# A change to a kernel

A Trainium2 kernel in Tile. Each change is traced through the code before it is run; then its result is given, and at the end why.

## The inputs

From the reference program:

~~~python
kernel_name = 'mk_sandwich_d1_jaxref_r2_b403cd'
_drawn_inputs = setup_inputs
def setup_inputs(seed: int=0):
    np.random.seed(seed)
    _w = jnp.asarray
    def _L0_attn_setup():
        import jax, jax.numpy as jnp
        import numpy as np
        H = 16
        W = 64
        NEG = -1000000000.0
        def _neighborhood(t, nb):
            tp = jnp.pad(t, ((0, 0), (W, W), (0, 0), (0, 0)))
            idx = jnp.arange(nb)[:, None] * W + jnp.arange(3 * W)[None, :]
            return tp[:, idx]
        key = jax.random.key(seed)
        k0, k1, k2 = jax.random.split(key, 3)
        B, N, C = (2, 2048, 512)
        x = jax.random.normal(k0, (B, N, C), dtype=jnp.float32)
        w_qkv = jax.random.normal(k1, (C, 3 * C), dtype=jnp.float32) * 0.02
        w_out = jax.random.normal(k2, (C, C), dtype=jnp.float32) * 0.02
        b_out = jnp.zeros((C,), dtype=jnp.float32)
        return {'x': x, 'w_qkv': w_qkv, 'w_out': w_out, 'b_out': b_out}
    _L0_attn_in = _L0_attn_setup()
    def _L0_ffn_setup():
        import jax, jax.numpy as jnp
        import numpy as np
        B, N, D = (4, 1024, 512)
        SPARSITY = 0.01
        key = jax.random.key(seed)
        k1, k2, k3 = jax.random.split(key, 3)
        x = jax.random.normal(k1, (B, N, D), dtype=jnp.float32)
        spatial = jax.random.normal(k2, (D, D), dtype=jnp.float32) * 0.02
        freq = jnp.fft.fft(spatial, axis=-1)
        k = int(D * SPARSITY)
        mag = jnp.abs(freq)
        kth = jax.lax.top_k(mag, k)[0][:, -1:]
        w_sparse = jnp.where(mag >= kth, freq, 0.0 + 0j)
        bias = jax.random.normal(k3, (D,), dtype=jnp.float32) * 0.01
        return {'x': x, 'w_freq_real': jnp.real(w_sparse).astype(jnp.float32), 'w_freq_imag': jnp.imag(w_sparse).astype(jnp.float32), 'bias': bias}
    _L0_ffn_in = _L0_ffn_setup()
    _d = {'L0_attn_x': _L0_attn_in['x'], 'L0_attn_w_qkv': _L0_attn_in['w_qkv'], 'L0_attn_w_out': _L0_attn_in['w_out'], 'L0_attn_b_out': _L0_attn_in['b_out'], 'L0_ffn_w_freq_real': _L0_ffn_in['w_freq_real'], 'L0_ffn_w_freq_imag': _L0_ffn_in['w_freq_imag'], 'L0_ffn_bias': _L0_ffn_in['bias']}
    _x0 = _d['L0_attn_x']
    _d['L0_attn_x'] = jax.random.normal(jax.random.fold_in(jax.random.key(seed), 1), (2, 8192, 512), dtype=_x0.dtype)
    del _x0
    return _d
def setup_inputs(seed=0):
    import zlib
    import numpy as np
    out = dict(_drawn_inputs(seed))
    spreads = {'L0_attn_b_out': (0.0, 0.1)}
    factors = {'L0_ffn_bias': 8.0}
    for name, (base, spread) in spreads.items():
        noise = np.random.default_rng([zlib.crc32(name.encode()), seed]).standard_normal(out[name].shape)
        drawn = base * np.exp(spread * noise) if base else spread * noise
        out[name] = jnp.asarray(drawn.astype(out[name].dtype))
    for name, factor in factors.items():
        out[name] = (out[name] * factor).astype(out[name].dtype)
    return out
~~~

## The kernel

This version passes the check below.

~~~python
import math
from collections import defaultdict
from contextlib import ExitStack
import numpy as np
import concourse.bass as bass
import concourse.tile as tile
from concourse import mybir
from concourse.masks import make_identity
from concourse._compat import with_exitstack
F32 = mybir.dt.float32
F32R = mybir.dt.float32r
AF = mybir.ActivationFunctionType
ALU = mybir.AluOpType
AX = mybir.AxisListType
P = 128
H = 16
W = 64
HALF = W // 2
EPS = 1e-5
MASKED = -1e30
LOWEST = -3e38
TB = 512
NB = TB // P
WIN = P + W
ROWS = 100
@with_exitstack
def kernel_body(
    ctx: ExitStack,
    tc: tile.TileContext,
    x: bass.AP,
    w_qkv: bass.AP,
    w_out: bass.AP,
    b_out: bass.AP,
    w_real: bass.AP,
    w_imag: bass.AP,
    f_bias: bass.AP,
    dft: bass.AP,
    masks: bass.AP,
    spread: bass.AP,
    fold: bass.AP,
    out: bass.AP,
):
    nc = tc.nc
    B, N, C = x.shape
    DH = C // H
    KC = C // P
    R = P // DH
    NCHUNK = N // TB
    NG = N // W
    SCALE = DH**-0.5
    K0 = NG
    KW = NG + TB + W
    const = ctx.enter_context(tc.tile_pool(name="const", bufs=1))
    dram = ctx.enter_context(tc.tile_pool(name="dram", bufs=1, space=bass.MemoryType.DRAM))
    ident = const.tile([P, P], F32, name="ident")
    make_identity(nc, ident)
    identr = const.tile([P, P], F32R, name="identr")
    nc.vector.tensor_copy(identr, ident)
    neghalf = const.tile([P, NB], F32, name="neghalf")
    nc.gpsimd.memset(neghalf, -0.5)
    qkd = [[dram.tile([4, P, N], F32, name=f"qkd_{b}_{c}") for c in range(KC)] for b in range(B)]
    kgd = [dram.tile([KC, 2, P, NG], F32, name=f"kgd_{b}") for b in range(B)]
    vd = [dram.tile([N, C], F32, name=f"vd_{b}") for b in range(B)]
    attd = [dram.tile([KC, P, N], F32, name=f"attd_{b}") for b in range(B)]
    wfd = dram.tile([C, C], F32, name="wfd")
    def passes(ps, pairs):
        terms = []
        for (wh, wl), (mh, ml) in pairs:
            terms += [(wh, mh), (wh, ml), (wl, mh)]
        for i, (w, m) in enumerate(terms):
            nc.tensor.matmul(ps, w, m, start=(i == 0), stop=(i == len(terms) - 1))
    def mean_rstd(pool, mv, n, name):
        r = pool.tile([P, NB], F32, tag="rstd", name=f"rstd_{name}", bufs=6)
        nc.gpsimd.tensor_scalar_add(r[:, :n], mv[:, :, 1], EPS)
        nc.gpsimd.tensor_tensor(r[:, :n], r[:, :n], neghalf[:, :n], ALU.pow)
        return r
    def stats(pool, mv, src, name):
        bs = pool.tile([P, 6], F32, tag="bs", name=f"bs_{name}", bufs=4)
        nc.vector.bn_stats(bs, src)
        nc.vector.bn_aggr(mv, bs)
    order = [(b, n) for b in range(B) for n in range(NCHUNK)]
    with ExitStack() as cx:
        wp = cx.enter_context(tc.tile_pool(name="wp", bufs=1))
        ld = cx.enter_context(tc.tile_pool(name="ld", bufs=2))
        ps_t = cx.enter_context(tc.tile_pool(name="ps_t", bufs=2, space=bass.MemoryType.PSUM))
        ps_m = cx.enter_context(tc.tile_pool(name="ps_m", bufs=6, space=bass.MemoryType.PSUM))
        wh = wp.tile([P, KC, 3 * C], F32R, name="wh")
        wl = wp.tile([P, KC, 3 * C], F32R, name="wl")
        xs = {}
        def load_x(k):
            if k < len(order):
                b, n = order[k]
                t = ld.tile([P, NB, C], F32, tag="x", name=f"x_{k}")
                nc.sync.dma_start(
                    out=t, in_=x[b, n * TB : (n + 1) * TB, :].rearrange("(j p) c -> p j c", p=P)
                )
                xs[k] = t
        with tc.tile_pool(name="setup", bufs=1) as sp:
            def split_of(src, shape, name, tag=None, bufs=1):
                hi = sp.tile(shape, F32R, tag=f"{tag or name}h", name=f"{name}_h", bufs=bufs)
                lo = sp.tile(shape, F32R, tag=f"{tag or name}l", name=f"{name}_l", bufs=bufs)
                nc.scalar.copy(hi, src)
                nc.vector.tensor_tensor(lo, src, hi, ALU.subtract)
                return hi, lo
            def loaded(src, name):
                hi = sp.tile([P, KC, C], F32R, name=f"{name}_h")
                lo = sp.tile([P, KC, C], F32R, name=f"{name}_l")
                for kc in range(KC):
                    t = sp.tile([P, C], F32, tag="raw", name=f"{name}_{kc}", bufs=4)
                    nc.sync.dma_start(out=t, in_=src[kc * P : (kc + 1) * P, :])
                    nc.scalar.copy(hi[:, kc], t)
                    nc.vector.tensor_tensor(lo[:, kc], t, hi[:, kc], ALU.subtract)
                return hi, lo
            wr = loaded(w_real, "wr")
            cs = loaded(dft[0], "cs")
            wi = loaded(w_imag, "wi")
            sn = loaded(dft[1], "sn")
            load_x(0)
            for kc in range(KC):
                for i in range(3):
                    cols = slice(i * C, (i + 1) * C)
                    t = sp.tile([P, C], F32, tag="raw", name=f"w_{kc}_{i}", bufs=4)
                    nc.sync.dma_start(out=t, in_=w_qkv[kc * P : (kc + 1) * P, cols])
                    nc.scalar.copy(wh[:, kc, cols], t)
                    nc.vector.tensor_tensor(wl[:, kc, cols], t, wh[:, kc, cols], ALU.subtract)
            load_x(1)
            def product(ps, terms):
                passes(
                    ps,
                    [
                        ((a[0][:, k, cols], a[1][:, k, cols]), (f[0][:, k], f[1][:, k]))
                        for a, f, cols in terms
                        for k in range(KC)
                    ],
                )
            aT = [sp.tile([P, KC, C], F32R, name=f"aT_{i}") for i in range(2)]
            bT = [sp.tile([P, KC, C], F32R, name=f"bT_{i}") for i in range(2)]
            for oc in range(KC):
                cols = slice(oc * P, (oc + 1) * P)
                pa = ps_m.tile([P, C], F32, tag="mm", name=f"pa_{oc}")
                product(pa, [(wr, cs, cols), (wi, sn, cols)])
                nc.scalar.copy(aT[0][:, oc], pa)
                nc.vector.tensor_tensor(aT[1][:, oc], pa, aT[0][:, oc], ALU.subtract)
                pb = ps_m.tile([P, C], F32, tag="mm", name=f"pb_{oc}")
                product(pb, [(wi, cs, cols)])
                pc = ps_m.tile([P, C], F32, tag="mm", name=f"pc_{oc}")
                product(pc, [(wr, sn, cols)])
                b1 = sp.tile([P, C], F32, tag="raw", name=f"b1_{oc}", bufs=4)
                nc.scalar.copy(b1, pb)
                b2 = sp.tile([P, C], F32, tag="raw", name=f"b2_{oc}", bufs=4)
                nc.vector.tensor_tensor(b2, pc, b1, ALU.subtract)
                nc.scalar.copy(bT[0][:, oc], b2)
                nc.vector.tensor_tensor(bT[1][:, oc], b2, bT[0][:, oc], ALU.subtract)
            for dc in range(KC):
                cols = slice(dc * P, (dc + 1) * P)
                pm = ps_m.tile([P, C], F32, tag="mm", name=f"pm_{dc}")
                product(pm, [(aT, cs, cols), (bT, sn, cols)])
                m = sp.tile([P, C], F32, tag="raw", name=f"m_{dc}", bufs=4)
                nc.scalar.mul(m, pm, 1.0 / C)
                nc.sync.dma_start(out=wfd[dc * P : (dc + 1) * P, :], in_=m)
        wk = cx.enter_context(tc.tile_pool(name="wk", bufs=2))
        xT = {}
        kgs = {}
        def prepare(k):
            st = {}
            def norm():
                mv = wk.tile([P, NB, 2], F32, tag="mv", name=f"mv_{k}")
                for j in range(NB):
                    stats(wk, mv[:, j, :], xs[k][:, j, :], f"x{k}_{j}")
                st["mv"], st["r"] = mv, mean_rstd(wk, mv, NB, f"x{k}")
                xT[k] = [wk.tile([P, KC, TB], F32R, tag=f"xT{i}", name=f"xT{i}_{k}") for i in range(2)]
            def trans(j):
                xn = wk.tile([P, C], F32, tag="xn", name=f"xn_{k}_{j}")
                nc.vector.tensor_scalar(
                    xn, xs[k][:, j, :], st["mv"][:, j, 0:1], st["r"][:, j : j + 1], ALU.subtract, ALU.mult
                )
                pt = ps_t.tile([P, KC, P], F32, tag="t", name=f"pt_{k}_{j}")
                for kc in range(KC):
                    nc.tensor.transpose(pt[:, kc, :], xn[:, kc * P : (kc + 1) * P], ident)
                hi, lo = (t[:, :, j * P : (j + 1) * P] for t in xT[k])
                nc.scalar.copy(hi, pt)
                nc.vector.tensor_tensor(lo, pt, hi, ALU.subtract)
                if j == NB - 1:
                    load_x(k + 2)
            return [norm] + [lambda j=j: trans(j) for j in range(NB)]
        def project(k, c, st, is_k):
            b, n = order[k]
            hi, lo = xT[k]
            pp = ps_m.tile([P, TB], F32, tag="mm", name=f"pp_{k}_{c}_{is_k}")
            cols = slice(is_k * C + c * P, is_k * C + (c + 1) * P)
            passes(pp, [((wh[:, kc, cols], wl[:, kc, cols]), (hi[:, kc], lo[:, kc])) for kc in range(KC)])
            nc.scalar.copy(st[:, 2 * is_k], pp)
            nc.vector.tensor_tensor(st[:, 2 * is_k + 1], pp, st[:, 2 * is_k], ALU.subtract)
            if is_k:
                G = TB // W
                nc.gpsimd.tensor_copy(kgs[b][:, c, :, n * G : (n + 1) * G], st[:, 2:4, ::W])
                nc.sync.dma_start(
                    out=qkd[b][c][:, :, n * TB : (n + 1) * TB].rearrange("i p t -> p i t"),
                    in_=st.bitcast(F32),
                )
        def values(k, j, vs):
            hi, lo = xT[k]
            toks = slice(j * P, (j + 1) * P)
            pv = ps_m.tile([P, C], F32, tag="mm", name=f"pv_{k}_{j}")
            passes(
                pv,
                [((hi[:, kc, toks], lo[:, kc, toks]), (wh[:, kc, 2 * C :], wl[:, kc, 2 * C :])) for kc in range(KC)],
            )
            if j % 2:
                nc.vector.tensor_copy(vs[:, j], pv)
            else:
                nc.scalar.copy(vs[:, j], pv)
        for st in prepare(0):
            st()
        for k, (b, n) in enumerate(order):
            if n == 0:
                kgs[b] = wk.tile([P, KC, 2, NG], F32R, tag="kgs", name=f"kgs_{b}")
            todo = prepare(k + 1) if k + 1 < len(order) else []
            for c in range(KC):
                st = wk.tile([P, 4, TB], F32R, tag="qk", name=f"qk_{k}_{c}", bufs=3)
                project(k, c, st, 0)
                if todo:
                    todo.pop(0)()
                project(k, c, st, 1)
            vs = wk.tile([P, NB, C], F32, tag="v", name=f"v_{k}")
            for j in range(NB):
                values(k, j, vs)
                if todo:
                    todo.pop(0)()
            nc.sync.dma_start(
                out=vd[b][n * TB : (n + 1) * TB, :].rearrange("(j p) c -> p j c", p=P), in_=vs
            )
            if n == NCHUNK - 1:
                nc.sync.dma_start(
                    out=kgd[b].rearrange("c i p g -> p c i g"), in_=kgs[b].bitcast(F32)
                )
    with ExitStack() as cx:
        kp = cx.enter_context(tc.tile_pool(name="kp", bufs=1))
        wk = cx.enter_context(tc.tile_pool(name="wk2", bufs=2))
        ps_s = cx.enter_context(tc.tile_pool(name="ps_s", bufs=2, space=bass.MemoryType.PSUM))
        ps_p = cx.enter_context(tc.tile_pool(name="ps_p", bufs=3, space=bass.MemoryType.PSUM))
        ps_n = cx.enter_context(tc.tile_pool(name="ps_n", bufs=2, space=bass.MemoryType.PSUM))
        ps_d = cx.enter_context(tc.tile_pool(name="ps_d", bufs=1, space=bass.MemoryType.PSUM))
        mask = kp.tile([P, 3, WIN], F32, name="mask")
        nc.sync.dma_start(out=mask, in_=masks.rearrange("v q k -> q v k"))
        bsel = kp.tile([2 * 8 * R, 8, P], F32R, name="bsel")
        ks = [kp.tile([ROWS, R, KW], F32R, name=f"ks_{c}") for c in range(KC)]
        t = wk.tile([2 * 8 * R, 8, P], F32, tag="ptg", name="spread_f", bufs=4)
        nc.sync.dma_start(out=t, in_=spread.rearrange("j k m -> k j m"))
        nc.vector.tensor_copy(bsel, t)
        t = wk.tile([ROWS, KW], F32, tag="ptl", name="fold_f", bufs=4)
        nc.sync.dma_start(out=t[96:ROWS, :], in_=fold)
        for c in range(KC):
            nc.vector.tensor_copy(
                ks[c][96:ROWS], t[96:ROWS, :].unsqueeze(1).to_broadcast([ROWS - 96, R, KW])
            )
        ones = kp.tile([P, 8, DH], F32, name="ones")
        nc.gpsimd.memset(ones, 0.0)
        for j in range(8):
            nc.gpsimd.memset(ones[:, j, j : j + 1], 1.0)
        units = [(b, n, c) for b in range(B) for n in range(NCHUNK) for c in range(KC)]
        QS, MX, PT, VT, NUM, DEN, VG, RR = {}, {}, {}, {}, {}, {}, {}, {}
        def heads(ap):
            return ap.rearrange("(r d) t -> d r t", d=DH)
        def load_unit(u):
            if not 0 <= u < len(units):
                return
            b, n, c = units[u]
            qs = wk.tile([ROWS, R, TB], F32R, tag="qs", name=f"qs_{u}", bufs=4)
            QS[u] = qs
            lo, hi = n * TB - HALF, (n + 1) * TB + HALF
            a, z = max(lo, 0), min(hi, N)
            if a > lo:
                nc.gpsimd.memset(ks[c][0:96, :, K0 : K0 + a - lo].bitcast(F32), 0.0)
            if z < hi:
                nc.gpsimd.memset(ks[c][0:96, :, K0 + z - lo : KW].bitcast(F32), 0.0)
            for g, (q, k) in enumerate([(0, 2), (0, 3), (1, 2)]):
                rows = slice(g * DH, (g + 1) * DH)
                nc.sync.dma_start(
                    out=qs[rows].bitcast(F32), in_=heads(qkd[b][c][q, :, n * TB : (n + 1) * TB])
                )
                nc.sync.dma_start(
                    out=ks[c][rows, :, K0 + a - lo : K0 + z - lo].bitcast(F32),
                    in_=heads(qkd[b][c][k, :, a:z]),
                )
                if n == 0:
                    nc.sync.dma_start(
                        out=ks[c][rows, :, 0:NG].bitcast(F32), in_=heads(kgd[b][c, k - 2])
                    )
        def load_values(b, n):
            vt = wk.tile([P, NB, C], F32, tag="vt", name=f"vt_{b}_{n}")
            vh = wk.tile([W, C], F32, tag="vh", name=f"vh_{b}_{n}")
            t0 = n * TB
            if n == 0:
                nc.gpsimd.memset(vh[0:HALF], 0.0)
                nc.sync.dma_start(out=vh[HALF:W], in_=vd[b][0:HALF, :])
            else:
                nc.sync.dma_start(out=vh, in_=vd[b][t0 - HALF : t0 + HALF, :])
            whole = NB if n < NCHUNK - 1 else NB - 1
            nc.sync.dma_start(
                out=vt[:, 0:whole],
                in_=vd[b][t0 + HALF : t0 + HALF + whole * P, :].rearrange("(m p) c -> p m c", p=P),
            )
            if whole < NB:
                nc.gpsimd.memset(vt[P - HALF :, whole], 0.0)
                nc.sync.dma_start(out=vt[0 : P - HALF, whole], in_=vd[b][t0 + HALF + whole * P :, :])
            if n == 0:
                VG[b] = wk.tile([NG, C], F32, tag="vg", name=f"vg_{b}")
                nc.sync.dma_start(out=VG[b], in_=vd[b].rearrange("(g w) c -> g w c", w=W)[:, 0, :])
            VT[b, n] = (vt, vh)
        def scores(u, i):
            b, n, c = units[u]
            j, r = divmod(i, R)
            if i == 0:
                MX[u] = wk.tile([P, NB, 2, R], F32, tag="mx", name=f"mx_{u}", bufs=3)
            mx = MX[u]
            qs = QS[u]
            ps = ps_s.tile([P, 2, WIN], F32, tag="s", name=f"s_{u}_{i}")
            k = ks[c][0:96, r, :]
            both = bass.AP(tensor=k.tensor, offset=k.offset, ap=[k.ap[0], [K0 + j * P, 2], [1, WIN]])
            nc.tensor.matmul(ps, qs[0:96, r, j * P : (j + 1) * P], both, start=True, stop=True)
            nc.vector.tensor_reduce(mx[:, j, 0, r : r + 1], ps[:, 0, 0:NG], AX.X, ALU.max)
            variant = 0 if n == 0 and j == 0 else 2 if n == NCHUNK - 1 and j == NB - 1 else 1
            junk = wk.tile([P, WIN], F32, tag="junk", name=f"junk_{u}_{i}")
            nc.vector.tensor_tensor_reduce(
                junk, ps[:, 1, :], mask[:, variant, :], 1.0, LOWEST, ALU.add, ALU.max, mx[:, j, 1, r : r + 1]
            )
        def negate(u):
            mx = MX.pop(u)
            mm = wk.tile([P, NB, 2, 2 * R], F32R, tag="mm", name=f"mm_{u}")
            flat = mx.rearrange("p j g r -> p j (g r)")
            nc.vector.tensor_scalar_mul(mm[:, :, 0], flat, -1.0)
            nc.vector.scalar_tensor_tensor(mm[:, :, 1], flat, -1.0, mm[:, :, 0], ALU.mult, ALU.subtract)
            MX[u] = mm
        def maxima(u):
            mm = MX.pop(u)
            pm = ps_s.tile([4 * R, NB, P], F32, tag="s", name=f"pm_{u}")
            for j in range(NB):
                nc.tensor.matmul(
                    pm[:, j], mm[:, j].rearrange("p i k -> p (i k)"), identr, start=True, stop=True
                )
            mr = wk.tile([4 * R, TB], F32R, tag="mr", name=f"mr_{u}")
            nc.scalar.copy(mr, pm.rearrange("k j q -> k (j q)"))
            md = dram.tile([4 * R, TB], F32, tag="md", name=f"md_{u}", bufs=3)
            nc.sync.dma_start(out=md, in_=mr.bitcast(F32))
            nc.sync.dma_start(
                out=QS[u][96:ROWS].bitcast(F32), in_=md.rearrange("(k r) t -> k r t", r=R)
            )
        def exp_pieces(u):
            b, n, c = units[u]
            qs = QS[u]
            pieces = []
            PT[u] = []
            def key_block(ps, r, lo, m, q0, w):
                nc.tensor.matmul(
                    ps, ks[c][0:ROWS, r, lo : lo + m], qs[0:ROWS, r, q0 : q0 + w], start=True, stop=True
                )
            for pair in range(R // 2):
                t = {}
                def start(t=t, pair=pair):
                    t["g"] = wk.tile([NG, 2, TB], F32, tag="ptg", name=f"ptg_{u}_{pair}", bufs=4)
                    t["l"] = wk.tile([P, 2, 4 * WIN], F32, tag="ptl", name=f"ptl_{u}_{pair}", bufs=4)
                    PT[u].append((t["g"], t["l"]))
                def glob(i, t=t, pair=pair):
                    if i == 0:
                        start(t, pair)
                    r = 2 * pair + i
                    ps = ps_p.tile([P, TB], F32, tag="p", name=f"pg_{u}_{r}")
                    key_block(ps[0:NG], r, 0, NG, 0, TB)
                    nc.scalar.activation(t["g"][:, i], ps[0:NG], AF.Exp, scale=SCALE)
                def first(i, t=t, pair=pair):
                    r = 2 * pair + i
                    ps = ps_p.tile([P, TB], F32, tag="p", name=f"pa_{u}_{r}")
                    key_block(ps[:, 0:WIN], r, K0 + W, P, 0, WIN)
                    key_block(ps[:, WIN : 2 * WIN], r, K0 + W + P, P, P, WIN)
                    key_block(ps[:, 2 * WIN :], r, K0 + W + 3 * P, P, 3 * P, P)
                    nc.scalar.activation(t["l"][:, i, 0 : 2 * WIN], ps[:, 0 : 2 * WIN], AF.Exp, scale=SCALE)
                    nc.scalar.activation(
                        t["l"][:, i, 3 * WIN : 3 * WIN + P], ps[:, 2 * WIN :], AF.Exp, scale=SCALE
                    )
                def second(t=t, pair=pair):
                    ps = ps_p.tile([P, TB], F32, tag="p", name=f"pb_{u}_{pair}")
                    for i in range(2):
                        r = 2 * pair + i
                        key_block(ps[:, i * WIN : (i + 1) * WIN], r, K0 + W + 2 * P, P, 2 * P, WIN)
                    for i in range(2):
                        r = 2 * pair + i
                        key_block(ps[0:W, 2 * WIN + i * W : 2 * WIN + (i + 1) * W], r, K0, W, 0, W)
                    pl = t["l"]
                    nc.scalar.activation(
                        pl[:, :, 2 * WIN : 3 * WIN],
                        ps[:, 0 : 2 * WIN].rearrange("p (i w) -> p i w", i=2),
                        AF.Exp,
                        scale=SCALE,
                    )
                    nc.scalar.activation(
                        pl[0:W, :, 3 * WIN + P :],
                        ps[0:W, 2 * WIN :].rearrange("p (i w) -> p i w", i=2),
                        AF.Exp,
                        scale=SCALE,
                    )
                    low = pl.rearrange("p i (m w) -> p (i m) w", w=WIN)[:, :, 0:P]
                    nc.gpsimd.affine_select(
                        low, low, [[0, 8], [1, P]], ALU.is_ge, 0.0, base=-1, channel_multiplier=-1
                    )
                    for i in range(2):
                        high = pl[:, i, 0 : 3 * WIN].rearrange("p (m w) -> p m w", w=WIN)[:, :, W:]
                        nc.gpsimd.affine_select(
                            high, high, [[0, 3], [-1, P]], ALU.is_ge, 0.0, base=0, channel_multiplier=1
                        )
                    tail = pl[:, :, 3 * WIN + W : 3 * WIN + P]
                    nc.gpsimd.affine_select(
                        tail, tail, [[0, 2], [-1, W]], ALU.is_ge, 0.0, base=0, channel_multiplier=1
                    )
                    half = pl[0:W, :, 3 * WIN + P :]
                    nc.gpsimd.affine_select(
                        half, half, [[0, 2], [-1, W]], ALU.is_ge, 0.0, base=0, channel_multiplier=1
                    )
                    if n == 0:
                        nc.gpsimd.memset(pl[0:HALF, :, 3 * WIN + P :], 0.0)
                    if n == NCHUNK - 1:
                        nc.gpsimd.memset(pl[P - HALF :, :, 3 * WIN : 3 * WIN + P], 0.0)
                pieces += [lambda f=glob: f(0), lambda f=first: f(0), lambda f=glob: f(1), lambda f=first: f(1), second]
            return pieces
        def value_pieces(u):
            b, n, c = units[u]
            vt, vh = VT[b, n]
            vg = VG[b]
            NUM[u] = wk.tile([P, 2, TB], F32, tag="num", name=f"num_{u}", bufs=8)
            if c == 0:
                DEN[b, n] = ps_d.tile([P, TB], F32, tag="d", name=f"den_{b}_{n}")
            den = DEN[b, n]
            acc = {}
            def each(fn):
                for r in range(R):
                    g, l = PT[u][r // 2]
                    fn(r, slice(r * DH, (r + 1) * DH), slice((c * R + r) * DH, (c * R + r + 1) * DH), g[:, r % 2], l[:, r % 2])
            def add(ps, rows, q0, w, lhsT, rhs, start):
                nc.tensor.matmul(
                    ps[rows, q0 : q0 + w],
                    lhsT,
                    rhs,
                    start=start,
                    stop=True,
                    skip_group_check=True,
                )
            def num_g():
                acc["g"] = ps_n.tile([P, TB], F32, tag="n", name=f"ng_{u}")
                each(lambda r, rows, cols, g, l: add(acc["g"], rows, 0, TB, vg[:, cols], g, True))
                nc.scalar.copy(NUM[u][:, 0], acc["g"])
            def den_g():
                each(lambda r, rows, cols, g, l: add(den, rows, 0, TB, ones[0:NG, 2 * c], g, c == 0))
            blocks = [(3 * WIN + P, W, 0, W)] + [
                (m * WIN, P, m * P, WIN if m < NB - 1 else P) for m in range(NB)
            ]
            def local(which, is_num):
                if is_num and 0 in which:
                    acc["l"] = ps_n.tile([P, TB], F32, tag="n", name=f"nl_{u}")
                ps = acc["l"] if is_num else den
                for i in which:
                    at, keys, q0, w = blocks[i]
                    v = vh if i == 0 else vt[:, i - 1]
                    each(
                        lambda r, rows, cols, g, l: add(
                            ps,
                            rows,
                            q0,
                            w,
                            v[:, cols] if is_num else ones[0:keys, 2 * c + 1],
                            l[0:keys, at : at + w],
                            is_num and i == 0,
                        )
                    )
                if is_num and len(blocks) - 1 in which:
                    nc.scalar.copy(NUM[u][:, 1], acc["l"])
            def last():
                local((3, 4), False)
                PT.pop(u)
                if c == KC - 1:
                    denominators(b, n)
            return [
                num_g,
                lambda: local((0, 1, 2), True),
                lambda: local((3, 4), True),
                den_g,
                lambda: local((0, 1, 2), False),
                last,
            ]
        def denominators(b, n):
            ds = wk.tile([P, TB], F32, tag="ds", name=f"ds_{b}_{n}")
            nc.scalar.copy(ds, DEN.pop((b, n)))
            dd = dram.tile([R * 8, TB], F32, tag="dd", name=f"dd_{b}_{n}", bufs=2)
            for r in range(R):
                nc.sync.dma_start(out=dd[r * 8 : (r + 1) * 8, :], in_=ds[r * DH : r * DH + 8, :])
            dc = wk.tile([P, R * 8 * TB // P], F32, tag="dc", name=f"dc_{b}_{n}")
            nc.sync.dma_start(out=dc, in_=dd.rearrange("k (a t) -> (k a) t", t=dc.shape[1]))
            RR[b, n] = dc
        def reciprocals(b, n):
            dc = RR.pop((b, n))
            rc = wk.tile(list(dc.shape), F32, tag="rc", name=f"rc_{b}_{n}")
            nc.vector.reciprocal(rc, dc)
            rs = wk.tile([P, 2, dc.shape[1]], F32R, tag="rs", name=f"rs_{b}_{n}")
            nc.vector.tensor_copy(rs[:, 0], rc)
            nc.vector.tensor_tensor(rs[:, 1], rc, rs[:, 0], ALU.subtract)
            rd = dram.tile([2, R * 8, TB], F32, tag="rd", name=f"rd_{b}_{n}", bufs=2)
            nc.sync.dma_start(
                out=rd.rearrange("i k (a t) -> (k a) i t", t=dc.shape[1]), in_=rs.bitcast(F32)
            )
            rr = wk.tile([2 * R * 8, TB], F32R, tag="rr", name=f"rr_{b}_{n}")
            nc.sync.dma_start(out=rr.bitcast(F32), in_=rd.rearrange("i k t -> (i k) t"))
            RR[b, n] = rr
        def combine(u):
            b, n, c = units[u]
            num = NUM.pop(u)
            for g in range(2):
                ps = ps_p.tile([P, TB], F32, tag="p", name=f"pr_{u}_{g}")
                nc.tensor.matmul(ps, bsel[:, 2 * c + g], RR[b, n], start=True, stop=True)
                nc.vector.tensor_tensor(num[:, g], ps, num[:, g], ALU.mult)
            att = wk.tile([P, TB], F32, tag="att", name=f"att_{u}")
            nc.gpsimd.tensor_tensor(att, num[:, 0], num[:, 1], ALU.add)
            nc.sync.dma_start(out=attd[b][c, :, n * TB : (n + 1) * TB], in_=att)
        later = defaultdict(list)
        NU = len(units)
        STEPS = R * NB
        PUT = [0, 1, 3, 4, 6, 8, 9, 11, 12, 14]
        PUT_V = [2, 4, 6, 9, 11, 14]
        load_unit(0)
        for s in range(-2, NU + 5):
            ex = exp_pieces(s) if 0 <= s < NU else []
            va = value_pieces(s - 1) if 0 <= s - 1 < NU else []
            for i in range(STEPS):
                for fn in later.pop((s, i), []):
                    fn()
                if i == 1 and 0 <= s + 1 < NU:
                    maxima(s + 1)
                if i == 4:
                    load_unit(s + 3)
                if i == 8 and 0 <= s + 1 < NU and units[s + 1][2] == 0:
                    load_values(*units[s + 1][:2])
                if 0 <= s + 2 < NU:
                    scores(s + 2, i)
                    if i == STEPS - 1:
                        negate(s + 2)
                if ex and i in PUT:
                    ex[PUT.index(i)]()
                if va and i in PUT_V:
                    va[PUT_V.index(i)]()
            if va and units[s - 1][2] == KC - 1:
                b, n, _ = units[s - 1]
                later[s + 1, 7].append(lambda b=b, n=n: reciprocals(b, n))
                for c in range(KC):
                    later[s + 2 + c // 2, 5 + 8 * (c % 2)].append(
                        lambda u=s - 1 - (KC - 1) + c: combine(u)
                    )
    with ExitStack() as cx:
        kp = cx.enter_context(tc.tile_pool(name="kp3", bufs=1))
        ld = cx.enter_context(tc.tile_pool(name="ld3", bufs=2))
        wk = cx.enter_context(tc.tile_pool(name="wk3", bufs=2))
        ps_o = cx.enter_context(tc.tile_pool(name="ps_o", bufs=3, space=bass.MemoryType.PSUM))
        ps_t = cx.enter_context(tc.tile_pool(name="ps_t3", bufs=2, space=bass.MemoryType.PSUM))
        ps_f = cx.enter_context(tc.tile_pool(name="ps_f", bufs=3, space=bass.MemoryType.PSUM))
        at, xs = {}, {}
        def load_chunk(k):
            if k >= len(order):
                return
            b, n = order[k]
            toks = slice(n * TB, (n + 1) * TB)
            t = ld.tile([P, KC, TB], F32, tag="att", name=f"att_{k}")
            nc.sync.dma_start(out=t, in_=attd[b][:, :, toks].rearrange("c p t -> p c t"))
            at[k] = t
            xs[k] = ld.tile([P, NB, C], F32, tag="x", name=f"x3_{k}", bufs=3)
            nc.sync.dma_start(out=xs[k], in_=x[b, toks, :].rearrange("(j p) c -> p j c", p=P))
        load_chunk(0)
        bo = kp.tile([P, C], F32, name="bo")
        bf = kp.tile([P, C], F32, name="bf")
        nc.sync.dma_start(out=bo, in_=b_out.partition_broadcast(P))
        nc.sync.dma_start(out=bf, in_=f_bias.partition_broadcast(P))
        def weights(src, name):
            hi = kp.tile([P, KC, C], F32R, name=f"{name}_h")
            lo = kp.tile([P, KC, C], F32R, name=f"{name}_l")
            t = kp.tile([P, KC, C], F32, name=f"{name}_f")
            nc.sync.dma_start(out=t, in_=src.rearrange("(k p) c -> p k c", p=P))
            nc.scalar.copy(hi, t)
            nc.vector.tensor_tensor(lo, t, hi, ALU.subtract)
            return hi, lo
        wo = weights(w_out, "wo")
        wf = weights(wfd, "wf")
        load_chunk(1)
        def split_att(k):
            hi = wk.tile([P, KC, TB], F32R, tag="ah", name=f"ah_{k}")
            lo = wk.tile([P, KC, TB], F32R, tag="al", name=f"al_{k}")
            t = at.pop(k)
            for c in range(KC):
                nc.scalar.copy(hi[:, c], t[:, c])
                nc.gpsimd.tensor_tensor(lo[:, c], t[:, c], hi[:, c], ALU.subtract)
            at[k] = (hi, lo)
        def add_normalized(ps, bias, res, name):
            t = wk.tile([P, C], F32, tag="t", name=f"t_{name}", bufs=3)
            nc.vector.tensor_tensor(t, ps, bias, ALU.add)
            mv = wk.tile([P, 1, 2], F32, tag="mv", name=f"mv_{name}", bufs=6)
            stats(wk, mv[:, 0, :], t, name)
            r = mean_rstd(wk, mv, 1, name)
            sh = wk.tile([P, 1], F32, tag="sh", name=f"sh_{name}", bufs=6)
            nc.gpsimd.tensor_tensor(sh, mv[:, 0, 0:1], r[:, 0:1], ALU.mult)
            nc.gpsimd.tensor_scalar_mul(sh, sh, -1.0)
            nc.scalar.activation(t, t, AF.Identity, bias=sh, scale=r[:, 0:1])
            nc.gpsimd.tensor_tensor(res, res, t, ALU.add)
        def steps_of(k, j):
            b, n = order[k]
            name = f"{k}_{j}"
            st = {}
            def project():
                if j == 0:
                    split_att(k)
                    load_chunk(k + 2)
                hi, lo = at[k]
                toks = slice(j * P, (j + 1) * P)
                ps = ps_o.tile([P, C], F32, tag="o", name=f"po_{name}")
                passes(ps, [((hi[:, c, toks], lo[:, c, toks]), (wo[0][:, c], wo[1][:, c])) for c in range(KC)])
                xt = xs[k][:, j, :]
                add_normalized(ps, bo, xt, f"a{name}")
                mv = wk.tile([P, 1, 2], F32, tag="mv", name=f"mvf_{name}", bufs=6)
                stats(wk, mv[:, 0, :], xt, f"f{name}")
                r = mean_rstd(wk, mv, 1, f"f{name}")
                st["xn"] = wk.tile([P, C], F32, tag="xn", name=f"xn3_{name}", bufs=4)
                nc.vector.tensor_scalar(st["xn"], xt, mv[:, 0, 0:1], r[:, 0:1], ALU.subtract, ALU.mult)
            def trans():
                pt = ps_t.tile([P, KC, P], F32, tag="t", name=f"pt3_{name}")
                for kc in range(KC):
                    nc.tensor.transpose(pt[:, kc, :], st["xn"][:, kc * P : (kc + 1) * P], ident)
                hi = wk.tile([P, KC, P], F32R, tag="xh", name=f"xh_{name}")
                lo = wk.tile([P, KC, P], F32R, tag="xl", name=f"xl_{name}")
                nc.scalar.copy(hi, pt)
                nc.vector.tensor_tensor(lo, pt, hi, ALU.subtract)
                st["xT"] = (hi, lo)
            def ffn():
                hi, lo = st["xT"]
                ps = ps_f.tile([P, C], F32, tag="f", name=f"pf_{name}")
                passes(ps, [((hi[:, c], lo[:, c]), (wf[0][:, c], wf[1][:, c])) for c in range(KC)])
                add_normalized(ps, bf, xs[k][:, j, :], f"o{name}")
                if j == NB - 1:
                    nc.sync.dma_start(
                        out=out[b, n * TB : (n + 1) * TB, :].rearrange("(j p) c -> p j c", p=P), in_=xs.pop(k)
                    )
            return project, trans, ffn
        blocks = [steps_of(k, j) for k in range(len(order)) for j in range(NB)]
        for i in range(len(blocks) + 2):
            if i >= 2:
                blocks[i - 2][1]()
            if i < len(blocks):
                blocks[i][0]()
            if i >= 2:
                blocks[i - 2][2]()
_INS = [
    "L0_attn_x",
    "L0_attn_w_qkv",
    "L0_attn_w_out",
    "L0_attn_b_out",
    "L0_ffn_w_freq_real",
    "L0_ffn_w_freq_imag",
    "L0_ffn_bias",
]
def _dft(n):
    turn = np.outer(np.arange(n), np.arange(n)) % n * (2.0 * math.pi / n)
    return np.stack([np.cos(turn), np.sin(turn)]).astype(np.float32)
def _masks():
    q = np.arange(P)[:, None]
    k = np.arange(WIN)[None, :]
    inside = (k >= q) & (k < q + W)
    seen = np.stack([inside & (k >= HALF), inside, inside & (k < P + HALF)])
    return np.where(seen, 0.0, MASKED).astype(np.float32)
def _spread(r, dh):
    s = np.zeros((8, 2, r, 8, r, dh), np.float32)
    for j in range(8):
        for h in range(r):
            s[j, :, h, j, h, :] = 1.0
    return s.reshape(8, 2 * r * 8, r * dh)
def _fold(ng):
    f = np.zeros((4, ng + TB + W), np.float32)
    f[0::2, :ng] = 1.0
    f[1::2, ng:] = 1.0
    return f
def kernel(**inputs):
    import concourse.bacc as bacc
    from concourse.bass_utils import run_bass_kernel_spmd
    nc = bacc.Bacc("TRN2", target_bir_lowering=False, num_devices=1)
    given = {name: np.ascontiguousarray(inputs[name]) for name in _INS}
    _, N, C = given["L0_attn_x"].shape
    given |= {"dft": _dft(C), "masks": _masks(), "spread": _spread(P // (C // H), C // H), "fold": _fold(N // W)}
    arrays, args = {}, []
    for name, a in given.items():
        arrays[f"in_{name}_dram"] = a
        args.append(
            nc.dram_tensor(f"in_{name}_dram", a.shape, mybir.dt.from_np(a.dtype), kind="ExternalInput").ap()
        )
    shape = given["L0_attn_x"].shape
    args.append(nc.dram_tensor("out_0_dram", shape, F32, kind="ExternalOutput").ap())
    with tile.TileContext(nc) as tc:
        kernel_body(tc, *args)
    r = run_bass_kernel_spmd(nc, [arrays], core_ids=[0])
    return r.results[0]["out_0_dram"]
~~~

## The check

Each version is built for the chip and then run in the instruction-level simulator with its race detector on. The run must end, and the outputs must be finite and agree with the reference within bounds. A version can fail by a data race, a semaphore race, a deadlock, NaN or inf, wrong values, a read of memory that it has not written, or a refusal by the build. The simulator fills memory that was never written with NaN and refuses most reads of bytes that still belong to an earlier tile. Tile gives a tile its slot at its first write; tiles of one tag take their slots in the order in which the code first writes them, while other ready work may be reordered; a deadlock over slots is found when the kernel is built.

## Change 1, to the kernel above

~~~diff
--- before.py
+++ after.py
@@ -79,6 +79,7 @@
         nc.vector.bn_stats(bs, src)
         nc.vector.bn_aggr(mv, bs)
     order = [(b, n) for b in range(B) for n in range(NCHUNK)]
+    ctx.enter_context(tc.manual_schedule())
     with ExitStack() as cx:
         wp = cx.enter_context(tc.tile_pool(name="wp", bufs=1))
         ld = cx.enter_context(tc.tile_pool(name="ld", bufs=2))
@@ -565,7 +566,7 @@
                 return
             b, n = order[k]
             toks = slice(n * TB, (n + 1) * TB)
-            t = ld.tile([P, KC, TB], F32, tag="att", name=f"att_{k}")
+            t = ld.tile([P, KC, TB], F32, tag="att", name=f"att_{k}", bufs=3)
             nc.sync.dma_start(out=t, in_=attd[b][:, :, toks].rearrange("c p t -> p c t"))
             at[k] = t
             xs[k] = ld.tile([P, NB, C], F32, tag="x", name=f"x3_{k}", bufs=3)
@@ -586,6 +587,7 @@
         wo = weights(w_out, "wo")
         wf = weights(wfd, "wf")
         load_chunk(1)
+        load_chunk(2)
         def split_att(k):
             hi = wk.tile([P, KC, TB], F32R, tag="ah", name=f"ah_{k}")
             lo = wk.tile([P, KC, TB], F32R, tag="al", name=f"al_{k}")
@@ -612,7 +614,6 @@
             def project():
                 if j == 0:
                     split_att(k)
-                    load_chunk(k + 2)
                 hi, lo = at[k]
                 toks = slice(j * P, (j + 1) * P)
                 ps = ps_o.tile([P, C], F32, tag="o", name=f"po_{name}")
@@ -642,6 +643,7 @@
                     nc.sync.dma_start(
                         out=out[b, n * TB : (n + 1) * TB, :].rearrange("(j p) c -> p j c", p=P), in_=xs.pop(k)
                     )
+                    load_chunk(k + 3)
             return project, trans, ffn
         blocks = [steps_of(k, j) for k in range(len(order)) for j in range(NB)]
         for i in range(len(blocks) + 2):
~~~

### Trace

1. The hunks in order.
 - Hunk 1: `ctx.enter_context(tc.manual_schedule())` after `order`; every later instruction of all three phases falls under it. No tile, shape or index changes.
 - Hunk 2: the tag `att` in pool `ld3` goes from 2 slots to 3; each is [128, 4, 512] F32, 8 KiB per partition.
 - Hunk 3: `load_chunk(2)` is added after `load_chunk(1)`.
 - Hunk 4: `load_chunk(k + 2)` is removed from `project`, j == 0.
 - Hunk 5: `load_chunk(k + 3)` is added after the output DMA in `ffn`, j == 3.

2. The body of `manual_schedule` is not printed. The name suggests that written order is kept on each engine. The question it raises: does any tile's first write need a slot whose last reader is written later? That could be a cycle in a fixed order. Each rotating tag needs this test.

3. Phase 3, tag `x`, 3 slots. In the old text, chunk k+2 was loaded at block 4k, while the last use of chunk k-1 is `ffn` of block 4k-1, run at trip 4k+1, so that load preceded the release in written order. In the new text, `in_=xs.pop(k)` is followed directly by `load_chunk(k + 3)`. Chunks 0, 1 and 2 fill the slots; chunk 3 takes chunk 0's slot after the output DMA at trip 5. The release comes earlier in the text, so no cycle remains here.

4. Does each chunk arrive before it is named? Chunk k+3 is loaded at trip 4k+5 and first read at trip 4(k+3) = 4k+12. For k = 0: 5 against 12. For k = 14: 61 against 68. For k = 28: chunk 31 at 117 against 124. For k = 29 and up, `if k >= len(order): return` with 32 chunks. Chunk 2 comes from hunk 3. Every `at[k]` and `xs[k]` key exists, once each.

5. Tag `att`: chunk 3 takes the slot of chunk 0, last read by `split_att(0)` at trip 0; the load stands at trip 5. Space in phase 3 is about 52 KiB weights and biases, 48 loads, 32 for `ah`/`al`, and some 24 for the rest: near 160 of about 208 KiB. It fits.

6. Other phase 3 tags. `xn` has 4 slots, written at trip i and read at i+2 before the next write. `xh`/`xl` are made and used within one trip. `ah`/`al` of chunk k-2 end with `project` of its block 3. `t`, `mv`, `sh` and the PSUM tiles are read within their own call. None looks forward.

7. Phase 1. `load_x(k + 2)` inside `prepare(k)` follows the last `trans`, which is the last reader of `x_k`. `xT` for k+1 is first written in trip k, after `values(k-1, 3)`. The five `todo` items are drained by four pops in the c loop and one at j = 0. `raw`, `qk`, `v` and `mm` are consumed before their slots return.

8. Phase 2, longest lives. `qs_u` and `ks[c]` are written at s = u-3, i = 4; unit u-4 finished `exp_pieces` at s = u-4, i = 14. `ptg`/`ptl` of unit s take those of s-2, whose `last` ran at s-1, i = 14; the pair 0 write is at s, i = 0. `DEN` has one bank: the first write at s = u0+1, i = 9, the previous copy at s = u0, i = 14.

9. `num`, 8 slots: with e the last unit of a group, `combine(e-3)` runs at s = e+3 and the tile e+5 that reuses its slot is written at e+6; `combine(e)` runs at e+4, i = 13, against e+9. `vt` for a group starting at u0 is loaded at u0-1; the group two back ended at u0-4. `rr` ends at e+4 and its slot returns two groups later. The last combine is at NU+3, inside the range to NU+4.

10. Could written order read DRAM too early? `qkd`, `kgd`, `vd`, `attd` and `wfd` are pool tiles, so Tile generates their waits, and each write stands before its read. `maxima(u)` at s = u-1 fills `QS[u][96:ROWS]` before `exp_pieces(u)` at s = u.

11. Lifetimes all close backwards in the text. The riskiest new access is the chunk k+3 load into chunk k's `x` slot, closed by the preceding `xs.pop(k)` output DMA. No arithmetic changes. The remaining doubt is the unprinted scheduling call; the forecast is a pass.

Verdict before the run: it passes the check (chance of passing: 88 in 100).

### Result

The version passed the check.

## Why change 1 passed

A near version deadlocked:

~~~text
DeadlockException: Deadlock detected!
Tile x3_3_38677 (needed by I-38678, InstDMACopy from kernel.py::573) is waiting for a slot of tag 'x' of pool 'ld3' (bufs=3); all of that tag's slots are held by x3_0_38404, x3_1_38424, x3_2_38438.
If the tiles on a line above must be live at the same time, raise bufs= for their tag or give some of them another tag.
  line 699, in kernel: with tile.TileContext(nc) as tc:
~~~

From that version to this one:

~~~diff
--- before.py
+++ after.py
@@ -567,5 +567,5 @@
             b, n = order[k]
             toks = slice(n * TB, (n + 1) * TB)
-            t = ld.tile([P, KC, TB], F32, tag="att", name=f"att_{k}")
+            t = ld.tile([P, KC, TB], F32, tag="att", name=f"att_{k}", bufs=3)
             nc.sync.dma_start(out=t, in_=attd[b][:, :, toks].rearrange("c p t -> p c t"))
             at[k] = t
@@ -588,4 +588,5 @@
         wf = weights(wfd, "wf")
         load_chunk(1)
+        load_chunk(2)
         def split_att(k):
             hi = wk.tile([P, KC, TB], F32R, tag="ah", name=f"ah_{k}")
@@ -614,5 +615,4 @@
                 if j == 0:
                     split_att(k)
-                    load_chunk(k + 2)
                 hi, lo = at[k]
                 toks = slice(j * P, (j + 1) * P)
@@ -644,4 +644,5 @@
                         out=out[b, n * TB : (n + 1) * TB, :].rearrange("(j p) c -> p j c", p=P), in_=xs.pop(k)
                     )
+                    load_chunk(k + 3)
             return project, trans, ffn
         blocks = [steps_of(k, j) for k in range(len(order)) for j in range(NB)]
~~~

The riskiest place is the `ld3` tag `x`, which has `bufs=3`. Chunk 3 needs the slot of chunk 0, and that slot is free only after the output DMA `in_=xs.pop(k)` in `ffn` of block 3, which runs at trip 5.

In the near version `load_chunk(k + 2)` stood under `if j == 0:` in `project`. Block 4 (k = 1) therefore asked for chunk 3 at trip 4, one trip before that release was written. The message shows this state: `x3_3_38677` waits while `x3_0_38404`, `x3_1_38424` and `x3_2_38438` hold every slot.

In the passing version `load_chunk(k + 3)` follows the `xs.pop(k)` DMA, so the request for chunk 3 comes after its release. The same holds for every later k up to 28, after which `load_chunk` returns. The first read of chunk k+3 is at trip 4k+12, seven trips after its load at 4k+5.

The deciding rule is that, with written order kept on each engine, a slot's release must be written before the request that reuses it if both are on the same engine, as here on `nc.sync`. The slot count and order come from the code. That `manual_schedule` keeps written order is likely, inferred from its name and the message, since its body is not printed. The deadlock arose in the build, so nothing reached a chip.

The trace in hindsight. The forecast was right, and step 3 decided it: it found that the old load "preceded the release in written order" (trip 4 against trip 5 for k = 1) and that the new one follows it. The near version's message confirms exactly that pair.



Step 2 rested on a guess about the unprinted `manual_schedule`. The near version's deadlock agrees with the guess, and the pass settles its doubt about forward-looking slots in the other tags for this build.

To carry over. When a change fixes the schedule to written order, check for each rotating tag that the last reader of the slot's old tile is written before the first write of the tile that reuses it, counting trips in a software-pipelined loop.
